# A change to a kernel

A Trainium2 kernel in raw Bass. Each change is traced through the code before it is run; then its result is given, and at the end why.

## The kernel

This version passes the check below. Parts that the changes do not touch are left out, as marked.

~~~python
from contextlib import ExitStack
from dataclasses import dataclass
import numpy as np
import concourse.bass as bass
from concourse import mybir
F32 = mybir.dt.float32
BF16 = mybir.dt.bfloat16
I32 = mybir.dt.int32
U32 = mybir.dt.uint32
ALU = mybir.AluOpType
ACT = mybir.ActivationFunctionType
AX = mybir.AxisListType
P = 128
B, S, D = 8, 256, 128
TPB = S // P
NT = B * TPB
H, HD = 16, 8
VW = HD + 1
BIG = -1.0e30
LEAST = -3.0e38
SLOTS2 = 16 * 320
# ... lines 22 to 27 stand in the diff
        self.sem, self.n = sem, n
    def credit(self, eng):
        eng.sem_inc(self.sem, self.n)
# ... lines 31 to 39 left out
    def step(self, ins):
        ins.then_inc(self.count.sem, 1)
        self.k += 1
        self.eng.wait_ge(self.count.sem, self.count.now(self.b, self.k))
# ... lines 44 to 59 left out
        def sb(name, shape, dt=F32):
            return ctx.enter_context(nc.sbuf_tensor(name, shape, dt))
# ... lines 62 to 70 left out
        self.ident = sb("ident", [P, P])
# ... lines 72 to 113 left out
def load_and_turn(nc, mem, w, dram):
    with ExitStack() as ctx:
        sems = ctx.enter_context(Semaphores(nc))
        def sb(name, shape, dt=F32):
            return ctx.enter_context(nc.sbuf_tensor(name, shape, dt))
        def sem(name):
            return sems(name)
# ... lines 121 to 142 left out
        lane, kind = sb("lane", [P, P], I32), sb("lane_kind", [P, 3, P], I32)
        slot = sb("lane_slot", [P, 2, P])
# ... lines 145 to 192 left out
        with nc.Block() as block:
            @block.sync
            def _(sp):
                sp.dma_start(mem.x[:], dram["x"].rearrange("b (t p) d -> p (b t) d", p=P)).then_inc(first, 16)
                for dst, src in lora_loads:
                    sp.dma_start(dst, src).then_inc(s_lora, 16)
                for dst, src in ctx_loads:
                    sp.dma_start(dst, src).then_inc(s_ctx, 16)
                for dst, src in rest:
                    sp.dma_start(dst, src).then_inc(s_rest, 16)
# ... lines 203 to 267 left out
            def _(pe):
                pe.wait_ge(built, 4)
                pe.wait_ge(s_lora, 16 * len(lora_loads))
                for i, (src, dst) in enumerate(turns):
# ... lines 272 to 283 left out
                    nc.tensor.transpose(psum[i % rings][0:src.shape[1], 0:r], src, mem.ident[0:r, 0:r]).then_inc(turned, 1)
            @block.scalar
            def _(act):
# ... lines 287 to 290 left out
                for i, (src, dst) in enumerate(turns):
                    if not by_dve[i]:
                        act.wait_ge(turned, i + 1)
                        nc.scalar.copy(dst, psum[i % rings][0:src.shape[1], 0:src.shape[0]]).then_inc(moved_act, 1)
            @block.vector
            def _(dve):
# ... lines 297 to 303 left out
                nc.vector.tensor_scalar(w["low4"][:], kind[:, 2, 0:1], 4.0, None, ALU.is_equal)
                for j in range(4):
                    nc.vector.tensor_scalar(w["rows4"][:, j:j + 1], kind[:, 0, 0:1], 8.0 * j, None, ALU.is_equal)
                    last = nc.vector.tensor_scalar(w["sel4"][:, j, :], slot[:, 1, :], float(j), None, ALU.is_equal)
# ... lines 308 to 313 left out
                steps.step(nc.vector.tensor_copy(w["desc"][:], w["desc_int"][:]))
                steps.step(nc.vector.tensor_copy(w["count"][:], w["count_int"][:]))
# ... lines 316 to 321 stand in the diff
                steps.step(nc.vector.tensor_scalar(w["offset"][:], w["offset"][:], 3, None, ALU.bitwise_and))
                steps.step(nc.vector.tensor_scalar(w["same"][:], w["offset"][:], 0.0, BIG, ALU.is_gt, ALU.mult))
                dve.wait_ge(s_ctx, 16 * len(ctx_loads))
                for j in range(3):
                    nc.vector.tensor_scalar(ffn_nat[:, j, :], ffn_int[:, j, :], float(np.float32(1.0 / 127.0)), None,
# ... lines 327 to 348 left out
def blanks(w):
    def rows(buffer, n, a, b):
        return buffer[0:n, a:b].rearrange("(a p) d -> p a d", p=P)
    def zeros(n):
# ... lines 353 to 361 stand in the diff
            (w["L2_ffn_w1"], dram["L2_ffn_w1"].rearrange("e d f -> d e f")),
            (w["L2_ffn_w2"], dram["L2_ffn_w2"].rearrange("e (c f) d -> f e c d", f=P)),
# ... lines 364 to 377 left out
def quad_heads(nc, mem, w, name, *, wq, wk, wv, wo, wq_rot=None, wk_rot=None, bq=None, bk=None, bv=None, bo=None,
# ... lines 379 to 381 left out
    RING = 3
# ... lines 383 to 385 left out
    with ExitStack() as ctx:
        sems = ctx.enter_context(Semaphores(nc))
        def sb(n, shape, dt=F32):
            return ctx.enter_context(nc.sbuf_tensor(f"{name}_{n}", shape, dt))
        def ps(n):
            return ctx.enter_context(nc.psum_tensor(f"{name}_{n}", [P, 512], F32))
        def sem(n):
            return sems(f"{name}_{n}")
        h = sb("h", [P, TPB, D])
        hT = sb("hT", [P, 2, S])
# ... lines 396 to 424 left out
        with nc.Block() as block:
            if loads:
                @block.sync
                def _(sp):
                    for dst, src in loads:
                        sp.dma_start(dst, src).then_inc(w["late"], 16)
                    for dst, src in clear:
                        sp.dma_start(dst, src).then_inc(w["zeroed"], 16)
            @block.gpsimd
            def _(pool):
# ... lines 435 to 444 left out
                for b in range(B):
# ... lines 446 to 462 left out
                    if biased:
# ... lines 464 to 466 left out
                        nc.gpsimd.tensor_tensor(at, at, out_bias[:].unsqueeze(1).to_broadcast([P, TPB, D]), ALU.add).then_inc(s_biased, 1)
            @block.tensor
            def _(pe):
# ... lines 470 to 488 left out
                def queries(b):
                    pe.wait_ge(s_hT, b + 1)
                    nc.tensor.matmul(psM[:, 0:S], wq, hT[:, b % 2, :], start=True, stop=True)
                    if rope:
                        nc.tensor.matmul(psM[:, S:2 * S], wq_rot, hT[:, b % 2, :], start=True, stop=True).then_inc(s_q, 1)
                    else:
                        nc.tensor.matmul(psM[:, S:2 * S], wk, source(b), start=True, stop=True).then_inc(s_q, 1)
                def keys(b):
                    pe.wait_ge(s_rq, b + 1)
                    nc.tensor.matmul(psM[:, 0:S], wk, hT[:, b % 2, :], start=True, stop=True)
                    nc.tensor.matmul(psM[:, S:2 * S], wk_rot, hT[:, b % 2, :], start=True, stop=True).then_inc(s_k, 1)
# ... lines 500 to 514 left out
                def score(m, a):
# ... lines 516 to 545 left out
                def logits(b, n, a):
# ... lines 547 to 647 left out
                for b in range(B):
                    for n in range(SLOTS):
# ... lines 650 to 654 left out
                        if i + 2 > RING:
                            pe.wait_ge(s_prob, i + 2 - RING)
# ... lines 657 to 701 left out
            def _(act):
# ... lines 703 to 709 left out
                nc.scalar.copy(wo_rows[:], psN[:, P:3 * P].rearrange("p (a n) -> p a n", a=2)).then_inc(s_rows_kept, 1)
                def keep_h(b):
# ... lines 712 to 714 left out
                    nc.scalar.copy(hT[:, b % 2, :], psM[:, 0:S]).then_inc(s_hT, 1)
                def keep_qk(b):
# ... lines 717 to 722 left out
                    for dst, at, bias, done in ((kT, psM[:, S:2 * S], bk, s_kT), (qT, psM[:, 0:S], bq, s_qT)):
                        if bias is None:
                            nc.scalar.copy(dst[:, b % 3, :], at).then_inc(done, 1)
                        else:
                            nc.scalar.activation(dst[:, b % 3, :], at, ACT.Identity, bias=w["bias_cols"][:, bias:bias + 1]).then_inc(done, 1)
                def keep_raw(b):
# ... lines 729 to 731 left out
                    nc.scalar.copy(raw[:], O).then_inc(s_raw, 1)
# ... lines 733 to 744 left out
                for b in range(B):
                    for n in range(SLOTS):
                        for a in range(2):
# ... lines 748 to 752 left out
                            nc.scalar.activation(probs[:, half, a, k, :], psL[i % RING][:], ACT.Exp, scale=scale).then_inc(s_prob, 1)
# ... lines 754 to 876 left out
def masked_heads(nc, mem, w, name, *, wo, bo, dram_mask, probs_at):
    SLOTS, ITEMS, SLOT = 8, 16, 32
    RING, PARTS = 3, 3
    SCORE_AT = ((0, 0), (0, 1), (2, 0), (2, 1), (2, 2), (2, 3), (0, 2), (0, 3))
    with ExitStack() as ctx:
        sems = ctx.enter_context(Semaphores(nc))
        def sb(n, shape, dt=F32):
            return ctx.enter_context(nc.sbuf_tensor(f"{name}_{n}", shape, dt))
        def ps(n):
            return ctx.enter_context(nc.psum_tensor(f"{name}_{n}", [P, 512], F32))
        def sem(n):
            return sems(f"{name}_{n}")
# ... lines 889 to 916 left out
        with nc.Block() as block:
            @block.sync
            def _(sp):
                for b in range(B):
                    if b >= 2:
                        sp.wait_ge(s_red, ITEMS * (b - 1))
                        sp.wait_ge(s_split, b - 1)
                    sp.dma_start(mrow[:, b % 2, :, :], dram_mask[b, 0, :, :].rearrange("(t p) k -> p t k", p=P)).then_inc(s_mask[b % 2], 16)
# ... lines 925 to 979 left out
            def _(pe):
# ... lines 981 to 998 left out
                def score(m, a):
# ... lines 1000 to 1016 left out
                def logits(b, n, a):
# ... lines 1018 to 1265 left out
def stick_heads(nc, mem, w, name, *, wq, wk, wv, wo, probs_at, scale):
# ... lines 1267 to 1269 left out
    with ExitStack() as ctx:
        sems = ctx.enter_context(Semaphores(nc))
        def sb(n, shape, dt=F32):
            return ctx.enter_context(nc.sbuf_tensor(f"{name}_{n}", shape, dt))
        def ps(n):
            return ctx.enter_context(nc.psum_tensor(f"{name}_{n}", [P, 512], F32))
        def sem(n):
            return sems(f"{name}_{n}")
        h = sb("h", [P, TPB, D])
        hT = sb("hT", [P, 2, S])
# ... lines 1280 to 1307 left out
        with nc.Block() as block:
# ... lines 1309 to 1336 left out
            def _(pe):
# ... lines 1338 to 1375 left out
                def logits(s):
# ... lines 1377 to 1642 left out
def lone_head(nc, mem, w, name, kind):
# ... lines 1644 to 1646 left out
    HB, TB = 4, 3
    with ExitStack() as ctx:
        sems = ctx.enter_context(Semaphores(nc))
        def sb(n, shape, dt=F32):
            return ctx.enter_context(nc.sbuf_tensor(f"{name}_{n}", shape, dt))
        def ps(n):
            return ctx.enter_context(nc.psum_tensor(f"{name}_{n}", [P, 512], F32))
        def sem(n):
            return sems(f"{name}_{n}")
        h, hT = sb("h", [P, HB, TPB, D]), sb("hT", [P, TB, S])
# ... lines 1657 to 1673 left out
        s_y, s_yt, s_yT, s_out, s_x = sem("y_ready"), sem("y_turned"), sem("yT_ready"), sem("out_done"), sem("x_done")
# ... lines 1675 to 1681 left out
        with nc.Block() as block:
# ... lines 1683 to 1691 left out
            def _(pe):
# ... lines 1693 to 1716 left out
                def score(b):
# ... lines 1718 to 1881 left out
            def _(dve):
# ... lines 1883 to 1925 left out
                def divide(b):
# ... lines 1927 to 1929 left out
                    nc.vector.tensor_tensor(y[:, b % 2, :, :], psO[0][:, 0:S].rearrange("p (t d) -> p t d", t=TPB),
                                            rec[:, b % 2, :].unsqueeze(2).to_broadcast([P, TPB, D]), ALU.mult).then_inc(s_y, 1)
# ... lines 1932 to 1980 left out
def normalize_and_turn(nc, mem, w, name, hT, h_all=None, router=None):
    with ExitStack() as ctx:
        sems = ctx.enter_context(Semaphores(nc))
        def sb(n, shape, dt=F32):
            return ctx.enter_context(nc.sbuf_tensor(f"{name}_{n}", shape, dt))
# ... lines 1986 to 1989 left out
        psR = ctx.enter_context(nc.psum_tensor(f"{name}_psR", [P, 512], F32))
# ... lines 1991 to 1995 left out
        with nc.Block() as block:
            @block.vector
            def _(dve):
# ... lines 1999 to 2009 left out
                def batch(b, final):
# ... lines 2011 to 2013 left out
                    if router:
                        gate, n, logits = router
# ... lines 2016 to 2021 left out
            def _(pe):
# ... lines 2023 to 2031 left out
                def batch(b, final):
                    if not final:
                        turn(b + 1)
                    if router:
                        gate, n, logits = router
# ... lines 2037 to 2045 left out
            def _(act):
                for c in (s_hT, s_all):
                    c.credit(act)
                with act.Fori(0, B) as b:
# ... lines 2050 to 2053 left out
                    nc.scalar.copy(part[:], psT[:, 0:S]).then_inc(s_hT.sem, 1)
                    act.wait_ge(s_hT.sem, s_hT.now(b, 1))
                    mem.settle(act)
                    nc.scalar.copy(hT[:, bass.ds(b * S, S)], part[:]).then_inc(s_all.sem, 1)
def experts(nc, mem, w, name, members, func, gates=None, stats=True):
# ... lines 2059 to 2066 left out
        def sb(n, shape, dt=F32):
            return ctx.enter_context(nc.sbuf_tensor(f"{name}_{n}", shape, dt))
# ... lines 2069 to 2167 left out
def turn_and_route(nc, mem, w, name, gate, n, logits, hT=None, h_all=None):
    CHUNK = 4
    CHUNKS = NT // CHUNK
    with ExitStack() as ctx:
        sems = ctx.enter_context(Semaphores(nc))
        def sb(name_, shape, dt=F32):
            return ctx.enter_context(nc.sbuf_tensor(f"{name}_{name_}", shape, dt))
        def ps(name_):
            return ctx.enter_context(nc.psum_tensor(f"{name}_{name_}", [P, 512], F32))
        def sem(name_):
            return sems(f"{name}_{name_}")
        if h_all is None:
            h_all = sb("h", [P, NT, D])
        if hT is None:
            hT = sb("hT", [P, NT * P])
# ... lines 2183 to 2185 left out
        with nc.Block() as block:
            @block.scalar
            def _(act):
# ... lines 2189 to 2192 left out
                for c in range(CHUNKS):
                    act.wait_ge(s_turned, c + 1)
                    nc.scalar.copy(hT[:, c * 512:(c + 1) * 512], psT[c][:]).then_inc(s_hT, 1)
            @block.vector
            def _(dve):
                for c in range(CHUNKS):
# ... lines 2199 to 2204 left out
                    nc.vector.tensor_tensor(h_all[:, at, :], h_all[:, at, :],
                                            mem.rstd[:, at].unsqueeze(2).to_broadcast([P, CHUNK, D]), ALU.mult).then_inc(s_h, 1)
                dve.wait_ge(s_routed, CHUNKS)
                nc.vector.tensor_copy(logits[:], psR[:, 0:NT * n].rearrange("p (t e) -> p t e", e=n)).then_inc(s_logits, 1)
# ... lines 2209 to 2223 left out
def choose_by_expert(nc, mem, w, name, logits, place, place_rows, gate_rows, E, keep):
    with ExitStack() as ctx:
        sems = ctx.enter_context(Semaphores(nc))
        def sb(n, shape, dt=F32):
            return ctx.enter_context(nc.sbuf_tensor(f"{name}_{n}", shape, dt))
        def sem(n):
            return sems(f"{name}_{n}")
# ... lines 2231 to 2233 left out
        rows, left = sb("rows", [R, S]), [sb(f"left{i}", [R, S]) for i in range(2)]
        best, mark, marked = sb("best", [R, 8]), sb("mark", [R, S]), sb("marked", [P, TPB, R])
        psR = ctx.enter_context(nc.psum_tensor(f"{name}_psR", [P, 512], F32))
# ... lines 2237 to 2239 left out
        s_mark, s_marked, s_ranked = sem("marks_ready"), sem("marks_kept"), sem("ranked")
        with nc.Block() as block:
            @block.vector
            def _(dve):
# ... lines 2244 to 2260 left out
                nc.vector.tensor_copy(marked[:], psC[:, 0:TPB * R].rearrange("p (t r) -> p t r", t=TPB)).then_inc(s_marked, 1)
                steps.step(nc.vector.tensor_tensor(gate_rows[:], mark[:], rows[:], ALU.mult))
                dve.wait_ge(s_ranked, 1)
                dve.wait_ge(s_marked, 1)
# ... lines 2265 to 2272 left out
            def _(pe):
# ... lines 2274 to 2281 left out
                pe.wait_ge(s_marked, 1)
# ... lines 2283 to 2288 left out
def chosen_experts(nc, mem, w, name, h_all, place, place_rows, gate_rows, w1, w2, spread_at, E, keep):
    CHUNKS, PAIRS = w1.shape[2] // P, B // 2
    R = B * E
    with ExitStack() as ctx:
        sems = ctx.enter_context(Semaphores(nc))
        def sb(n, shape, dt=F32):
            return ctx.enter_context(nc.sbuf_tensor(f"{name}_{n}", shape, dt))
        def ps(n):
            return ctx.enter_context(nc.psum_tensor(f"{name}_{n}", [P, 512], F32))
        def sem(n):
            return sems(f"{name}_{n}")
# ... lines 2300 to 2303 left out
        psU, psY, psB, psX = ([ps(f"{n}{i}") for i in range(2)] for n in ("psU", "psY", "psB", "psX"))
        s_pick, s_in, s_inner = sem("picked"), sem("gathered"), sem("inner_ready")
        s_up, s_hid, s_down, s_y = sem("up_done"), sem("hidden_ready"), sem("down_done"), sem("y_ready")
        s_wide, s_gate, s_put, s_out, s_x, s_bn = sem("widened"), sem("gates_wide"), sem("put_ready"), sem("out_done"), sem("x_done"), sem("stats_done")
        with nc.Block() as block:
            @block.vector
            def _(dve):
# ... lines 2311 to 2323 left out
                def add(b):
                    dve.wait_ge(s_out, b + 1)
                    xb = mem.x[:, b * TPB:(b + 1) * TPB, :]
                    nc.vector.tensor_tensor(xb, xb, psX[b % 2][:, 0:S].rearrange("p (t d) -> p t d", t=TPB), ALU.add).then_inc(s_x, 1)
# ... lines 2328 to 2347 left out
            def _(pe):
# ... lines 2349 to 2372 left out
                def down(e):
                    pe.wait_ge(s_hid, (e + 1) * CHUNKS)
                    if e >= 2:
                        pe.wait_ge(s_y, e - 1)
# ... lines 2377 to 2404 left out
                pe.wait_ge(s_y, E)
# ... lines 2406 to 2408 left out
            def _(act):
                act.preload_act_table(ACT.Gelu)
                def keep_y(e):
                    act.wait_ge(s_down, e + 1)
                    nc.scalar.copy(inner[:, e, :], psY[e % 2][:]).then_inc(s_y, 1)
                def keep_gates(i):
# ... lines 2415 to 2417 left out
                    nc.scalar.copy(wide[:, i % 2, :], psB[i % 2][:, S:2 * S]).then_inc(s_gate, 1)
                for b in range(B):
                    act.wait_ge(s_in, b + 1)
                    nc.scalar.copy(inner[:, :, b * keep:(b + 1) * keep], psX[b % 2][:].rearrange("p (e k) -> p e k", e=E)).then_inc(s_inner, 1)
# ... lines 2422 to 2440 left out
def slots_of_two(nc, mem, w, name, logits, rows, slot, E, capacity):
    with ExitStack() as ctx:
        sems = ctx.enter_context(Semaphores(nc))
        def sb(n, shape, dt=F32):
            return ctx.enter_context(nc.sbuf_tensor(f"{name}_{n}", shape, dt))
        def sem(n):
            return sems(f"{name}_{n}")
# ... lines 2448 to 2451 left out
        total, rank, at, fits = (sb(n, [P, NT, 1]) for n in ("total", "rank", "at", "fits"))
        ahead = sb("ahead", [P, NT, E])
        psR = ctx.enter_context(nc.psum_tensor(f"{name}_psR", [P, 2, NT, E], F32))
        chain, e_done, ranked, counted = sem("chain"), sem("exp_done"), sem("ranked"), sem("counted")
        with nc.Block() as block:
            @block.scalar
            def _(act):
                act.preload_act_table_set("natural_log_exp_and_others")
                nc.scalar.activation(probs[:], logits[:], ACT.Exp, scale=-1.0).then_inc(e_done, 1)
# ... lines 2461 to 2484 left out
                    steps.step(nc.vector.tensor_copy(rows[:, i, :, D], w["token"][:, i, :]))
# ... lines 2486 to 2496 left out
                    steps.step(nc.vector.tensor_tensor(at[:], at[:], w["token"][:, i, :].unsqueeze(2), ALU.subtract))
                    steps.step(nc.vector.tensor_tensor(at[:], at[:], fits[:], ALU.mult))
                    steps.step(nc.vector.tensor_tensor(at[:], at[:], w["token"][:, i, :].unsqueeze(2), ALU.add))
                    steps.step(nc.vector.tensor_scalar(slot[:, i, :], at[:, :, 0], float(E * capacity), None, ALU.add))
def slot_experts(nc, mem, w, name, rows, slot, w1, w2, packed, unpacked, E, capacity):
    PAIRS, CHUNKS = E // 2, w1.shape[2] // P
    TILES = 2 * capacity // P
    UNITS = 2 * CHUNKS
    with ExitStack() as ctx:
        sems = ctx.enter_context(Semaphores(nc))
        def sb(n, shape, dt=F32):
            return ctx.enter_context(nc.sbuf_tensor(f"{name}_{n}", shape, dt))
        def ps(n):
            return ctx.enter_context(nc.psum_tensor(f"{name}_{n}", [P, 512], F32))
        def sem(n):
            return sems(f"{name}_{n}")
        xe, xT = sb("rows", [P, 3, TILES, ROW2]), sb("rowsT", [P, 2, 2 * capacity])
        hid, y = sb("hidden", [P, 2, UNITS, capacity]), sb("y", [P, 2, TILES, D])
        side, ids = sb("side", [P, PAIRS, TILES, 2]), sb("ids", [P, PAIRS, TILES], U32)
        back_rows = sb("back_rows", [P, 2, NT, D])
        psX, psU, psY = [ps(f"psX{i}") for i in range(2)], [ps(f"psU{i}") for i in range(3)], [ps(f"psY{i}") for i in range(2)]
        s_scatter, s_load, s_store = sem("scattered"), [sem(f"rows_loaded{i}") for i in range(3)], [sem(f"y_stored{i}") for i in range(2)]
        s_turned, s_xT, s_up, s_hid, s_down, s_y = (sem(n) for n in (
# ... lines 2520 to 2522 left out
        def rows_of(buffer, c):
            return buffer[2 * capacity * c:2 * capacity * (c + 1), :].rearrange("(t p) d -> p t d", p=P)
        with nc.Block() as block:
            @block.gpsimd
            def _(pool):
                pool.wait_ge(w["zeroed"], 16 * len(blanks(w)))
                for t in range(NT):
                    for i in range(2):
                        nc.gpsimd.indirect_dma_start(packed, bass.IndirectOffsetOnAxis(ap=slot[:, i, t:t + 1], axis=0),
                                                     rows[:, i, t, :], None).then_inc(s_scatter, 16)
                for c in range(PAIRS):
                    pool.wait_ge(s_y, c + 1)
                    for t in range(TILES):
                        nc.gpsimd.indirect_dma_start(unpacked, bass.IndirectOffsetOnAxis(ap=ids[:, c, t:t + 1], axis=0),
                                                     y[:, c % 2, t, :], None).then_inc(s_store[c % 2], 16)
            @block.sync
            def _(sp):
                def load(c):
                    if c >= 3:
                        sp.wait_ge(s_turned, c - 2)
                        sp.wait_ge(s_side, c - 2)
                    sp.dma_start(xe[:, c % 3, :, :], rows_of(packed, c)).then_inc(s_load[c % 3], 16)
                sp.wait_ge(s_scatter, 16 * 2 * NT)
                for c in range(PAIRS):
                    load(c)
                for i in range(2):
                    sp.wait_ge(s_store[i], 16 * TILES * (PAIRS // 2))
                for b in range(B):
                    for i in range(2):
                        first = i * B * S + b * S
                        sp.dma_start(back_rows[:, i, b * TPB:(b + 1) * TPB, :],
                                     unpacked[first:first + S, :].rearrange("(t p) d -> p t d", p=P)).then_inc(s_back[b], 16)
            @block.tensor
            def _(pe):
# ... lines 2557 to 2563 left out
                def up(c):
                    pe.wait_ge(s_xT, c + 1)
                    for k in range(UNITS):
# ... lines 2567 to 2570 left out
                        nc.tensor.matmul(psU[u % 3][:, 0:capacity], w1[:, 2 * c + j, f * P:(f + 1) * P],
                                         xT[:, c % 2, j * capacity:(j + 1) * capacity], start=True, stop=True).then_inc(s_up, 1)
                def down(c):
                    pe.wait_ge(s_hid, UNITS * (c + 1))
                    if c >= 1:
                        pe.wait_ge(s_y, c)
# ... lines 2577 to 2613 left out
            def _(dve):
                def keep_rows(c):
# ... lines 2616 to 2619 left out
                    nc.vector.tensor_copy(side[:, c, :, :], xe[:, c % 3, :, D:ROW2]).then_inc(s_side, 1)
                    nc.vector.tensor_copy(xT[:, c % 2, 0:4 * P], psX[0][:])
                    nc.vector.tensor_copy(xT[:, c % 2, 4 * P:TILES * P], psX[1][:, 0:(TILES - 4) * P]).then_inc(s_xT, 1)
                def keep_y(c):
                    dve.wait_ge(s_down, c + 1)
                    if c >= 2:
                        dve.wait_ge(s_store[c % 2], 16 * TILES * (c // 2))
# ... lines 2627 to 2631 left out
                    last.then_inc(s_y, 1)
                def add(b):
                    dve.wait_ge(s_back[b], 16 * 2)
                    at = slice(b * TPB, (b + 1) * TPB)
                    for i in range(2):
                        nc.vector.tensor_tensor(mem.x[:, at, :], mem.x[:, at, :], back_rows[:, i, at, :], ALU.add).then_inc(s_x, 1)
# ... lines 2638 to 2650 left out
                        keep_rows(c + 1)
                    if c >= 1:
                        keep_y(c - 1)
# ... lines 2654 to 2667 stand in the diff
    ONE = every.shape[1] // (E + 1)
    UP, DOWN = FF, 2 * FF
    with ExitStack() as ctx:
        sems = ctx.enter_context(Semaphores(nc))
        def sb(n, shape, dt=F32):
            return ctx.enter_context(nc.sbuf_tensor(f"{name}_{n}", shape, dt))
        def ps(n):
            return ctx.enter_context(nc.psum_tensor(f"{name}_{n}", [P, 512], F32))
        def sem(n):
            return sems(f"{name}_{n}")
        wide = [P, NT, E]
        top, key, equal, one = sb("top", [P, NT, 1]), sb("key", [P, NT, 1]), sb("equal", wide), sb("onehot", wide)
        score, rank = sb("score", [P, NT]), sb("rank", [P, NT, 1])
        before = [sb(f"ahead{i}", [P, 8 + NT, E]) for i in range(2)]
        ends = [sb(f"ends{i}", [P, 1, 4 + E]) for i in range(2)]
        used = sb("used", [P, 1, E], I32)
# ... lines 2684 to 2690 stand in the diff
        psG, psU, psY = ([ps(f"{n}{i}") for i in range(2)] for n in ("psG", "psU", "psY"))
        psR, psX = ps("psR"), ps("psX")
        chain, e_done, s_one, s_ranked = sem("chain"), sem("exp_done"), sem("chosen"), sem("ranked")
        s_scaled, s_slot, s_offset, s_scatter = sem("rows_scaled"), sem("slots_ready"), sem("offsets_ready"), sem("scattered")
        s_load, s_store = [sem(f"rows_loaded{j}") for j in range(GROUPS)], sem("y_stored")
# ... lines 2696 to 2702 stand in the diff
        def rows_of(buffer, j):
            g = group(j)
            return buffer[P * g[0]:P * (g[-1] + 1), :].rearrange("(t p) d -> p t d", p=P)
        def down_group(i):
            return i // CHUNK
# ... lines 2708 to 2737 stand in the diff
                    at = slice(c * CHUNK, (c + 1) * CHUNK)
                    sp.dma_start(final[:, at, :], mem.x[:, at, :]).then_inc(s_out, 16)
                sp.wait_ge(s_out, 16 * CHUNKS)
            @block.tensor
            def _(pe):
                def shared_up(c):
                    for f in range(PARTS):
                        if c >= 1:
                            pe.wait_ge(s_hid, PARTS * (c - 1) + f + 1)
                        nc.tensor.matmul(psG[f][:], common[:, f * P:(f + 1) * P], hT[:, c * WIDE:(c + 1) * WIDE], start=True, stop=True)
                        nc.tensor.matmul(psU[f][:], common[:, UP + f * P:UP + (f + 1) * P], hT[:, c * WIDE:(c + 1) * WIDE], start=True, stop=True).then_inc(s_up, 1)
                def shared_down(c):
# ... lines 2750 to 2752 left out
                    for t in range(CHUNK):
                        for f in range(PARTS):
                            last = nc.tensor.matmul(psY[c % 2][:, t * D:(t + 1) * D], hid[:, c % 2, f, t * P:(t + 1) * P],
                                                    common[:, DOWN + f * D:DOWN + (f + 1) * D],
                                                    start=f == 0, stop=f == PARTS - 1)
                    last.then_inc(s_down, 1)
                def turn(j):
                    pe.wait_ge(s_load[j], 16)
# ... lines 2761 to 2767 stand in the diff
                    pe.wait_ge(s_xT, j + 1)
                    if i < 2:
# ... lines 2770 to 2772 left out
                    pe.wait_ge(s_mine, i + 1)
                    rows, own = xT[:, j % 2, k * P:(k + 1) * P], mine[:, i % RING, :]
# ... lines 2775 to 2777 left out
                        last = nc.tensor.matmul(psU[i % 2][:, f * P:(f + 1) * P], own[:, UP + f * P:UP + (f + 1) * P], rows, start=True, stop=True)
                    last.then_inc(s_tup, 1)
# ... lines 2780 to 2785 stand in the diff
                        else:
                            pe.wait_ge(s_add, CHUNKS)
                    for f in range(PARTS):
                        last = nc.tensor.matmul(psY[j % 2][:, k * D:(k + 1) * D], hid[:, i % 2, 0, f * P:(f + 1) * P],
                                                mine[:, i % RING, DOWN + f * D:DOWN + (f + 1) * D], start=f == 0, stop=f == PARTS - 1)
                    last.then_inc(s_tdown, 1)
# ... lines 2792 to 2801 left out
                for i in range(TILES + 1):
                    if i < TILES:
                        if i % CHUNK == 0 and down_group(i) + 1 < GROUPS:
                            turn(down_group(i) + 1)
                        tile_up(i)
                    if i >= 1:
# ... lines 2808 to 2813 stand in the diff
                for c in range(CHUNKS):
                    for f in range(PARTS):
                        u = PARTS * c + f
                        act.wait_ge(s_up, u + 1)
# ... lines 2818 to 2823 stand in the diff
                        if i < 2:
                            act.wait_ge(s_hid, PARTS * CHUNKS)
# ... lines 2826 to 2831 stand in the diff
                        act.wait_ge(s_tdown, i)
                        nc.scalar.copy(y[:, g[0]:g[-1] + 1, :], psY[j % 2][:, 0:len(g) * D].rearrange("p (t d) -> p t d", d=D)).then_inc(s_y, 1)
            @block.vector
            def _(dve):
# ... lines 2836 to 2843 left out
                def shared_add(c):
                    dve.wait_ge(s_down, c + 1)
# ... lines 2846 to 2853 stand in the diff
                    nc.vector.tensor_copy(xT[:, j % 2, 0:n], psX[:, 0:n]).then_inc(s_xT, 1)
                def tile_hidden(i):
                    dve.wait_ge(s_tact, i + 1)
                    if i >= 2:
                        dve.wait_ge(s_tdown, i - 1)
# ... lines 2859 to 2864 stand in the diff
                    nc.vector.memset(before[i][:, 0:8, :], 0.0)
                    last = nc.vector.memset(ends[i][:, :, 0:4], 0.0)
                steps.step(last)
                dve.wait_ge(e_done, 1)
                steps.step(nc.vector.tensor_scalar(score[:], score[:], 1.0, None, ALU.add))
                steps.step(nc.vector.reciprocal(score[:], score[:]))
# ... lines 2871 to 2877 left out
                steps.step(nc.vector.tensor_scalar(used[:], ahead[:, 7 + NT:8 + NT, :], float(P - 1), None, ALU.add))
# ... lines 2879 to 2886 left out
                steps.step(nc.vector.tensor_tensor(equal[:], equal[:], one[:], ALU.mult))
                steps.step(nc.vector.tensor_reduce(rank[:], equal[:], AX.X, ALU.add))
# ... lines 2889 to 2895 stand in the diff
                steps.step(nc.vector.tensor_reduce(expert[:], past[:], AX.X, ALU.add))
                nc.vector.tensor_scalar(offset[:], expert[:, :, 0], float(E - 1), float(ONE), ALU.min, ALU.mult).then_inc(s_offset, 1)
                for c in range(CHUNKS + 1):
                    if c < CHUNKS:
# ... lines 2900 to 2910 stand in the diff
                    dve.wait_ge(s_add, c + 1)
                    nc.vector.tensor_tensor(mem.x[:, at, :], mem.x[:, at, :], back_rows[:, at, :], ALU.add).then_inc(s_x, 1)
def decoder(nc, dram, out):
    with ExitStack() as ctx:
        def sb(name, shape, dt=F32):
            return ctx.enter_context(nc.sbuf_tensor(name, shape, dt))
        mem = Mem(nc, ctx)
# ... lines 2918 to 2939 left out
        w["offset"] = sb("offset", [P, P], I32)
        w["sel"], w["nm"] = sb("sel", [P, H, P], BF16), sb("neg_max", [P, S], BF16)
        w["rows"] = sb("head_rows", [P, H])
# ... lines 2943 to 2945 left out
        w["neg_tri"], w["neg_ones"], w["ones"], w["earlier"] = (sb(n, [P, P]) for n in ("neg_tri", "neg_ones", "ones", "earlier"))
        w["count"], w["count_int"] = sb("count_from_one", [P, GN]), sb("count_int", [P, GN], I32)
# ... lines 2948 to 2957 stand in the diff
        at, tb = w["causal"][:], w["trinity"]
        causal = Hidden(at, None, at, (at, None, at))
        trinity = Hidden(tb[:, 0, 0:P], tb[:, 1, 0:P], tb[:, 1, P:S], (tb[:, 0, 0:P], tb[:, 1, 0:P], tb[:, 1, P:S]))
        qk = float(HD) ** -0.5
        W0 = w["L0_attn_w_attn"]
        quad_heads(nc, mem, w, "L0a", wq=W0[:, 0:P], wk=W0[:, P:2 * P], wv=W0[:, 2 * P:3 * P], wo=w["L0_attn_w_proj"][:],
                   bq=0, bk=1, bv=2, bo=0, mask=causal, scale=qk, loads=first_experts(w, dram),
                   clear=blanks(w))
        quad_heads(nc, mem, w, "L0x", wq=w["L0_xattn_Wq"][:], wk=w["L0_xattn_Wk"][:], wv=w["L0_xattn_Wv"][:],
                   wo=w["L0_xattn_Wo"][:], bq=3, bk=4, bv=5, bo=1, cross=True, mask=trinity, scale=qk)
        with nc.sbuf_tensor("hT0", [P, NT * P], F32) as hT:
            normalize_and_turn(nc, mem, w, "L0n", hT)
# ... lines 2970 to 2974 left out
        with nc.sbuf_tensor("h1", [P, NT, D], F32) as h_all, nc.sbuf_tensor("logits1", [P, NT, 8], F32) as logits, \
                nc.sbuf_tensor("place1", [P, TPB, B * 8], F32) as place, nc.sbuf_tensor("place_rows1", [B * 8, S], BF16) as place_rows, \
                nc.sbuf_tensor("gate_rows1", [B * 8, S], F32) as gate_rows:
            turn_and_route(nc, mem, w, "L1n", w["L1_ffn_gate_w"][:], 8, logits, h_all=h_all)
            choose_by_expert(nc, mem, w, "L1r", logits, place, place_rows, gate_rows, 8, keep)
            chosen_experts(nc, mem, w, "L1f", h_all, place, place_rows, gate_rows, w["L1_ffn_w1"], w["L1_ffn_w2"],
# ... lines 2981 to 2985 left out
        with nc.sbuf_tensor("h2", [P, 2, NT, ROW2], F32) as rows, nc.sbuf_tensor("logits2", [P, NT, 16], F32) as logits, \
                nc.sbuf_tensor("slot2", [P, 2, NT], U32) as slot:
            turn_and_route(nc, mem, w, "L2n", w["L2_ffn_gate_w"][:], 16, logits, h_all=rows[:, 0, :, 0:D])
            slots_of_two(nc, mem, w, "L2r", logits, rows, slot, 16, capacity)
# ... lines 2990 to 2999 stand in the diff
        "L0_ffn_w_up", "L0_ffn_w_down", "L1_attn_Wq", "L1_attn_Wk", "L1_attn_Wv", "L1_attn_Wo", "L1_xattn_Wgq",
        "L1_xattn_bgq", "L1_xattn_Wgk", "L1_xattn_bgk", "L1_xattn_w_gate", "L1_xattn_b_gate", "L1_xattn_Wh",
        "L1_xattn_bh", "L1_ffn_gate_w", "L1_ffn_w1", "L1_ffn_w2", "L2_attn_Wq", "L2_attn_Wk", "L2_attn_Wv", "L2_attn_Wo",
        "L2_xattn_Wq", "L2_xattn_Wk", "L2_xattn_Wv", "L2_ffn_gate_w", "L2_ffn_w1", "L2_ffn_w2", "L3_xattn_wo_w",
        "L3_xattn_wo_b", "L3_ffn_router_w", "L3_ffn_expert_gate", "L3_ffn_expert_up", "L3_ffn_expert_down",
        "L3_ffn_shared_gate", "L3_ffn_shared_up", "L3_ffn_shared_down"]
ROPE_BASE = 10000.0
def rope_table():
    inv = (1.0 / ROPE_BASE ** (np.arange(0, HD, 2, dtype=np.float32) / HD)).astype(np.float32)
    angle = np.outer(np.arange(S, dtype=np.float32), inv).astype(np.float32)
    angle = np.concatenate([angle, angle], axis=1).T
# ... lines 3011 to 3027 left out
~~~

## The check

Each version is built for the chip and then run in the instruction-level simulator with its race detector on. The run must end, and the outputs must be finite and agree with the reference within bounds. A version can fail by a data race, a semaphore race, a deadlock, NaN or inf, wrong values, a read of memory that it has not written, or a refusal by the build. The simulator fills memory that was never written with NaN and refuses most reads of bytes that still belong to an earlier tile.

## Change 1, to the kernel above

~~~diff
--- before.py
+++ after.py
@@ -22,6 +22,7 @@
 ROWS2 = SLOTS2 + 2 * B * S
 ROW2 = P + 2
 TILES3 = B * S // P + 7
+ROW3 = P + 2
 EPS = 1e-5
 class Count:
     def __init__(self, sem, n):
@@ -316,6 +317,7 @@
                 steps.step(nc.vector.tensor_copy(w["token"][:], w["token_int"][:]))
                 steps.step(nc.vector.memset(w["blank"][:], 0.0))
                 steps.step(nc.vector.tensor_copy(w["blank"][:, :, 0], w["blank_int"][:]))
+                steps.step(nc.vector.tensor_scalar(w["blank"][:, :, 2], w["blank"][:, :, 0], float(-B * S), None, ALU.add))
                 steps.step(nc.vector.tensor_copy(w["tile_at"][:], w["tile_int"][:]))
                 steps.step(nc.vector.tensor_scalar(w["slot_int"][:], lane[:, 0:1], GN - 1, None, ALU.bitwise_and))
                 steps.step(nc.vector.tensor_scalar(w["slot_col"][:], w["slot_int"][:], 1.0, None, ALU.add))
@@ -353,9 +355,10 @@
         return w["zeros"][:].unsqueeze(1).to_broadcast([P, n // P, D])
     return [
         (rows(w["packed"], SLOTS2, 0, D), zeros(SLOTS2)),
-        (rows(w["packed"], SLOTS2, D, ROW2), w["blank"][:]),
+        (rows(w["packed"], SLOTS2, D, ROW2), w["blank"][:, :, 0:2]),
         (rows(w["unpacked"], 2 * B * S, 0, D), zeros(2 * B * S)),
         (rows(w["sorted"], TILES3 * P, 0, D), zeros(TILES3 * P)),
+        (rows(w["sorted"], TILES3 * P, D, ROW3), w["blank"][:, 0:TILES3, 2:4]),
     ]
 def last_experts(w, dram):
     return [
@@ -2654,14 +2657,14 @@
                 for b in range(B):
                     add(b)
                     stats(b)
-def one_expert(nc, mem, w, name, hT, h_all, logits, packed, unpacked, out, E):
+def one_expert(nc, mem, w, name, hT, rows, logits, packed, unpacked, out, E):
     CHUNK = 4
     CHUNKS = NT // CHUNK
     WIDE = CHUNK * P
     TILES = NT + E - 1
     GROUPS = (TILES + CHUNK - 1) // CHUNK
     FF = w["L3_ffn_gate"].shape[2]
-    RING = 3
+    RING = 4
     PARTS = FF // P
     SHIFTS = (1, 2, 4, 8)
     every = w["L3_experts"]
@@ -2684,7 +2687,8 @@
         slot = sb("slot", [P, NT], U32)
         past, expert, offset = sb("past", [P, TILES, E]), sb("expert", [P, TILES, 1]), sb("expert_offset", [P, TILES], I32)
         act_out, hid = sb("act_out", [P, 2, WIDE]), sb("hidden", [P, 2, PARTS, WIDE])
-        xe, xT, y = sb("rows", [P, TILES, D]), sb("rowsT", [P, 2, WIDE]), sb("y", [P, TILES, D])
+        xe, xT, y = sb("rows", [P, TILES, ROW3]), sb("rowsT", [P, 2, WIDE]), sb("y", [P, TILES, D])
+        ids = sb("ids", [P, TILES], U32)
         back_rows = sb("back_rows", [P, NT, D])
         mine = sb("weights", [P, RING, ONE])
         common = every[:, E * ONE:(E + 1) * ONE]
@@ -2696,7 +2700,8 @@
         s_up, s_act, s_hid, s_down, s_add = (sem(n) for n in ("up_done", "act_ready", "hidden_ready", "down_done", "shared_added"))
         s_turned, s_xT, s_back, s_x, s_out = (sem(n) for n in ("rows_turned", "rowsT_ready", "rows_back", "x_done", "stored"))
         s_tup, s_tact, s_thid, s_tdown, s_y = (sem(n) for n in ("tile_up", "tile_act", "tile_hidden", "tile_down", "y_ready"))
-        s_mine = sem("weights_copied")
+        s_mine, s_down_mine = sem("up_weights_copied"), sem("down_weights_copied")
+        s_ids, s_marked = sem("ids_ready"), sem("rows_marked")
         backs = [s_back] + [sem(f"rows_back{c}") for c in range(1, CHUNKS)]
         def group(j):
             return range(CHUNK * j, min(CHUNK * (j + 1), TILES))
@@ -2708,30 +2713,29 @@
         with nc.Block() as block:
             @block.gpsimd
             def _(pool):
+                pool.wait_ge(w["zeroed"], 16 * len(blanks(w)))
+                pool.wait_ge(s_marked, 1)
                 pool.wait_ge(s_slot, 1)
                 for t in range(NT):
                     if t % CHUNK == 0:
                         pool.wait_ge(s_scaled, t // CHUNK + 1)
                     nc.gpsimd.indirect_dma_start(packed, bass.IndirectOffsetOnAxis(ap=slot[:, t:t + 1], axis=0),
-                                                 h_all[:, t, :], None).then_inc(s_scatter, 16)
-                pool.wait_ge(s_offset, 1)
+                                                 rows[:, t, :], None).then_inc(s_scatter, 16)
                 for i in range(TILES):
-                    at = pool.value_load(offset[0:1, i:i + 1], min_val=0, max_val=(E - 1) * ONE)
-                    if i >= RING:
-                        pool.wait_ge(s_tdown, i - RING + 1)
-                    nc.gpsimd.tensor_copy(mine[:, i % RING, :], every[:, bass.ds(at, ONE)]).then_inc(s_mine, 1)
-                pool.wait_ge(s_store, 16 * GROUPS)
-                for t in range(NT):
-                    nc.gpsimd.indirect_dma_start(back_rows[:, t, :], None, unpacked,
-                                                 bass.IndirectOffsetOnAxis(ap=slot[:, t:t + 1], axis=0)).then_inc(backs[t // CHUNK], 16)
+                    if i % CHUNK == 0:
+                        pool.wait_ge(s_ids, i // CHUNK + 1)
+                        pool.wait_ge(s_y, i // CHUNK + 1)
+                    nc.gpsimd.indirect_dma_start(unpacked, bass.IndirectOffsetOnAxis(ap=ids[:, i:i + 1], axis=0),
+                                                 y[:, i, :], None).then_inc(s_store, 16)
             @block.sync
             def _(sp):
                 sp.wait_ge(s_scatter, 16 * NT)
                 for j in range(GROUPS):
                     sp.dma_start(xe[:, group(j)[0]:group(j)[-1] + 1, :], rows_of(packed, j)).then_inc(s_load[j], 16)
-                for j in range(GROUPS):
-                    sp.wait_ge(s_y, j + 1)
-                    sp.dma_start(rows_of(unpacked, j), y[:, group(j)[0]:group(j)[-1] + 1, :]).then_inc(s_store, 16)
+                sp.wait_ge(s_store, 16 * TILES)
+                for c in range(CHUNKS):
+                    sp.dma_start(back_rows[:, c * CHUNK:(c + 1) * CHUNK, :],
+                                 unpacked[c * WIDE:(c + 1) * WIDE, :].rearrange("(t p) d -> p t d", p=P)).then_inc(backs[c], 16)
                 final = out.rearrange("b (t p) d -> p (b t) d", p=P)
                 for c in range(CHUNKS):
                     sp.wait_ge(s_x, c + 1)
@@ -2761,7 +2765,7 @@
                     if j >= 1:
                         pe.wait_ge(s_xT, j)
                     for k, i in enumerate(group(j)):
-                        last = nc.tensor.transpose(psX[:, k * P:(k + 1) * P], xe[:, i, :], mem.ident[:])
+                        last = nc.tensor.transpose(psX[:, k * P:(k + 1) * P], xe[:, i, 0:D], mem.ident[:])
                     last.then_inc(s_turned, 1)
                 def tile_up(i):
                     j, k = divmod(i, CHUNK)
@@ -2780,6 +2784,7 @@
                 def tile_down(i):
                     j, k = divmod(i, CHUNK)
                     pe.wait_ge(s_thid, i + 1)
+                    pe.wait_ge(s_down_mine, i + 1)
                     if k == 0:
                         if j >= 2:
                             pe.wait_ge(s_y, j - 1)
@@ -2808,6 +2813,11 @@
                         tile_down(i - 1)
             @block.scalar
             def _(act):
+                def own_up(i):
+                    at = act.value_load(offset[0:1, i:i + 1], min_val=0, max_val=(E - 1) * ONE)
+                    if i >= RING:
+                        act.wait_ge(s_tup, i - RING + 1)
+                    nc.scalar.copy(mine[:, i % RING, 0:DOWN], every[:, bass.ds(at, DOWN)]).then_inc(s_mine, 1)
                 act.wait_ge(chain, 1)
                 nc.scalar.activation(score[:], top[:, :, 0], ACT.Exp, scale=-1.0).then_inc(e_done, 1)
                 act.preload_act_table(ACT.Silu)
@@ -2818,6 +2828,9 @@
                         if u >= 2:
                             act.wait_ge(s_hid, u - 1)
                         nc.scalar.activation(act_out[:, f, :], psG[f][:], ACT.Silu).then_inc(s_act, 1)
+                act.wait_ge(s_offset, 1)
+                for i in range(RING - 1):
+                    own_up(i)
                 for i in range(TILES + 1):
                     if i < TILES:
                         act.wait_ge(s_tup, i + 1)
@@ -2826,6 +2839,8 @@
                         else:
                             act.wait_ge(s_thid, i - 1)
                         nc.scalar.activation(act_out[:, i % 2, 0:FF], psG[i % 2][:, 0:FF], ACT.Silu).then_inc(s_tact, 1)
+                        if i + RING - 1 < TILES:
+                            own_up(i + RING - 1)
                     if i >= 1 and (i % CHUNK == 0 or i == TILES):
                         j = (i - 1) // CHUNK
                         g = group(j)
@@ -2846,8 +2861,15 @@
                     at = slice(c * CHUNK, (c + 1) * CHUNK)
                     nc.vector.tensor_tensor(mem.x[:, at, :], mem.x[:, at, :], psY[c % 2][:].rearrange("p (t d) -> p t d", d=D),
                                             ALU.add).then_inc(s_add, 1)
+                def own_down(i):
+                    at = dve.value_load(offset[0:1, i:i + 1], min_val=0, max_val=(E - 1) * ONE)
+                    if i >= RING:
+                        dve.wait_ge(s_tdown, i - RING + 1)
+                    nc.vector.tensor_copy(mine[:, i % RING, DOWN:ONE], every[:, bass.ds(at + DOWN, ONE - DOWN)]).then_inc(s_down_mine, 1)
                 def keep_rows(j):
                     dve.wait_ge(s_turned, j + 1)
+                    at = slice(group(j)[0], group(j)[-1] + 1)
+                    nc.vector.tensor_copy(ids[:, at], xe[:, at, D]).then_inc(s_ids, 1)
                     if j >= 2:
                         dve.wait_ge(s_tup, CHUNK * (j - 1))
                     n = len(group(j)) * P
@@ -2859,6 +2881,7 @@
                     else:
                         dve.wait_ge(s_down, CHUNKS)
                     nc.vector.tensor_tensor(hid[:, i % 2, 0, 0:FF], act_out[:, i % 2, 0:FF], psU[i % 2][:, 0:FF], ALU.mult).then_inc(s_thid, 1)
+                nc.vector.tensor_copy(rows[:, :, D:ROW3], w["token"][:, 0, :].unsqueeze(2).to_broadcast([P, NT, 2])).then_inc(s_marked, 1)
                 first_best(nc, steps, w, logits[:], top[:], equal[:], key[:], one[:], E)
                 dve.sem_inc(s_one, 1)
                 for i in range(2):
@@ -2889,7 +2912,7 @@
                 nc.vector.tensor_copy(slot[:], rank[:, :, 0]).then_inc(s_slot, 1)
                 for c in range(CHUNKS):
                     at = slice(c * CHUNK, (c + 1) * CHUNK)
-                    nc.vector.tensor_tensor(h_all[:, at, :], h_all[:, at, :], score[:, at].unsqueeze(2).to_broadcast([P, CHUNK, D]),
+                    nc.vector.tensor_tensor(rows[:, at, 0:D], rows[:, at, 0:D], score[:, at].unsqueeze(2).to_broadcast([P, CHUNK, D]),
                                             ALU.mult).then_inc(s_scaled, 1)
                 steps.step(nc.vector.tensor_tensor(past[:], w["tile_at"][:].unsqueeze(2).to_broadcast([P, TILES, E]),
                                                    stops.to_broadcast([P, TILES, E]), ALU.is_ge))
@@ -2900,11 +2923,16 @@
                         shared_hidden(c)
                     if c >= 1:
                         shared_add(c - 1)
+                dve.wait_ge(s_offset, 1)
+                for i in range(RING - 1):
+                    own_down(i)
                 keep_rows(0)
                 for i in range(TILES):
                     if i % CHUNK == 0 and i // CHUNK + 1 < GROUPS:
                         keep_rows(i // CHUNK + 1)
                     tile_hidden(i)
+                    if i + RING - 1 < TILES:
+                        own_down(i + RING - 1)
                 for c in range(CHUNKS):
                     at = slice(c * CHUNK, (c + 1) * CHUNK)
                     dve.wait_ge(backs[c], 16 * CHUNK)
@@ -2948,10 +2976,11 @@
         w["slot_col"], w["slot_int"] = sb("slot_column", [P, 1]), sb("slot_int", [P, 1], I32)
         w["desc"], w["desc_int"] = sb("desc", [P, 16]), sb("desc_int", [P, 16], I32)
         w["token"], w["token_int"], w["zeros"] = sb("token", [P, 2, NT]), sb("token_int", [P, 2, NT], I32), sb("zeros", [P, D])
-        w["blank"], w["blank_int"] = sb("blank_ids", [P, SLOTS2 // P, 2]), sb("blank_int", [P, SLOTS2 // P], I32)
+        w["blank"], w["blank_int"] = sb("blank_ids", [P, SLOTS2 // P, 4]), sb("blank_int", [P, SLOTS2 // P], I32)
         w["tile_at"], w["tile_int"] = sb("tile_at", [P, NT + 7]), sb("tile_int", [P, NT + 7], I32)
         w["packed"], w["unpacked"] = (nc.dram_tensor(n, (ROWS2, d), F32, kind="Internal").ap() for n, d in (("packed_rows", ROW2), ("unpacked_rows", D)))
-        w["sorted"] = nc.dram_tensor("sorted_rows", (TILES3 * P, D), F32, kind="Internal").ap()
+        w["sorted"] = nc.dram_tensor("sorted_rows", (TILES3 * P, ROW3), F32, kind="Internal").ap()
+        w["results"] = nc.dram_tensor("result_rows", (B * S + TILES3 * P, D), F32, kind="Internal").ap()
         w["zeroed"] = ctx.enter_context(nc.semaphore("rows_zeroed"))
         w["late"] = ctx.enter_context(nc.semaphore("experts_loaded"))
         load_and_turn(nc, mem, w, dram)
@@ -2990,10 +3019,10 @@
             slot_experts(nc, mem, w, "L2f", rows, slot, w["L2_ffn_w1"], w["L2_ffn_w2"], w["packed"], w["unpacked"], 16, capacity)
         lone_head(nc, mem, w, "L3a", "dilated")
         masked_heads(nc, mem, w, "L3x", wo=w["L3_xattn_wo_w"][:], bo=3, dram_mask=dram["mask_Bx1xSxS2_ff0"], probs_at=w["scores"][:])
-        with nc.sbuf_tensor("hT3", [P, NT * P], F32) as hT, nc.sbuf_tensor("h3", [P, NT, D], F32) as h_all, \
+        with nc.sbuf_tensor("hT3", [P, NT * P], F32) as hT, nc.sbuf_tensor("h3", [P, NT, ROW3], F32) as rows, \
                 nc.sbuf_tensor("logits3", [P, NT, 8], F32) as logits:
-            turn_and_route(nc, mem, w, "L3n", w["L3_ffn_router_w"][:], 8, logits, hT=hT, h_all=h_all)
-            one_expert(nc, mem, w, "L3f", hT, h_all, logits, w["sorted"], w["unpacked"][0:TILES3 * P, :], out, 8)
+            turn_and_route(nc, mem, w, "L3n", w["L3_ffn_router_w"][:], 8, logits, hT=hT, h_all=rows[:, :, 0:D])
+            one_expert(nc, mem, w, "L3f", hT, rows, logits, w["sorted"], w["results"], out, 8)
 _INS = ["x", "ctx_1024", "mask_Bx1xSxS2_ff0", "L0_attn_w_attn", "L0_attn_b_attn", "L0_attn_la_attn", "L0_attn_lb_attn",
         "L0_attn_w_proj", "L0_attn_b_proj", "L0_attn_la_proj", "L0_attn_lb_proj", "L0_xattn_Wq", "L0_xattn_bq",
         "L0_xattn_Wk", "L0_xattn_bk", "L0_xattn_Wv", "L0_xattn_bv", "L0_xattn_Wo", "L0_xattn_bo", "L0_ffn_w_gate",
~~~

### Trace

1. The diff in order.
   - `ROW3 = P + 2` = 130.
   - `blank` grows from 2 to 4 columns, and column 2 gets `blank[:, :, 0] - 2048`.
   - `blanks(w)` goes from 4 to 5 entries. The new one writes columns 128:130 of `sorted`.
   - `one_expert` takes `rows` instead of `h_all`, and `RING` goes from 3 to 4.
   - `xe` rows become 130 wide. `ids` [P, TILES] U32 is new.
   - Semaphores `s_down_mine`, `s_ids` and `s_marked` are new.
   - The Pool scatters 130-wide rows, drops the weight copies and the gather back, and scatters `y` by `ids`.
   - SP drops the store of `y` and instead loads `back_rows`, one DMA per chunk.
   - PE slices `xe` to 0:D and waits on `s_down_mine`.
   - ACT gets `own_up`; DVE gets `own_down`, the `ids` copy and the mark copy.
   - `decoder` gets `results` and a wider `sorted` and `h3`.

2. Sizes. `NT` = 8 × 2 = 16, `TILES` = 16 + 8 - 1 = 23, and `GROUPS` = 26 // 4 = 6, the last group being tiles 20 to 22. `CHUNKS` = 4 and `WIDE` = 512. `TILES3` = 23, which agrees with `TILES`. `results` has 2048 + 2944 = 4992 rows.

3. Blank ids. Is column 2 written before the DMA that sends it? The memset, the `blank_int` copy and the new subtraction are all passed through `steps.step`, each waiting for its own increment, in `load_and_turn`. The DMA leaves in the later `quad_heads` block through `clear=blanks(w)`. Column 3 keeps the memset's zero. `blank[:, 0:TILES3, 2:4]` is [128, 23, 2] and its target is [128, 23, 2], so the shapes agree. The values of `blank_int` are set in a line left out. Both waits on `w["zeroed"]` use `len(blanks(w))`, so they become 80 together.

4. Marked rows. Is every byte of `rows[:, t, :]` written before the scatter? Columns 0:128 come from `turn_and_route` and the scaling, behind `s_scaled` ≥ t // 4 + 1. Columns 128:130 come from the DVE copy of `token`, behind `s_marked` ≥ 1. Slots come behind `s_slot` ≥ 1. All three waits are on the Pool ahead of the scatter, so its source is complete.

5. Row loads. SP waits `s_scatter` ≥ 256 = 16 × 16, the full total, before loading `xe`. The scatter's row is 130 floats and `sorted` is 130 wide. The transpose takes `xe[:, i, 0:D]`, 128 × 128, legal as before.

6. Weights, upper half. ACT waits `s_offset` ≥ 1 and then calls `own_up(0..2)`, with no slot wait. At loop i = 0 it calls `own_up(3)`, into the empty slot 3. At i = 1, `own_up(4)` reuses slot 0 and waits `s_tup` ≥ 1, already met since ACT waited `s_tup` ≥ 2. At i = 19, `own_up(22)` waits `s_tup` ≥ 19, also met. `tile_up(i)` waits `s_mine` ≥ i + 1. The bytes 0:DOWN are disjoint from those of `own_down`, so the two writers do not meet.

7. Weights, lower half. `own_down(4)` is called after `tile_hidden(1)` and waits `s_tdown` ≥ 1, that is `tile_down(0)`. PE reaches `tile_down(0)` after `tile_up(1)`; it needs `s_thid` ≥ 1 and `s_down_mine` ≥ 1, both given earlier by DVE. For the last call, `own_down(22)` at i = 19, it needs `s_tdown` ≥ 19, `tile_down(18)`, which needs `s_thid` ≥ 19, already given. Does `keep_rows(5)` at i = 16 block this chain? It needs `s_turned` ≥ 6, and PE issues `turn(5)` before `tile_up(16)`. No cycle shows. With `at` at most 7 × ONE, the slice `at + DOWN` of length ONE - DOWN ends at 8 × ONE, inside `every`.

8. Scattering `y`. `keep_rows(j)` follows `s_turned` ≥ j + 1, which follows `s_load[j]`, so column D of `xe` has landed before it is copied to `ids`. For group j the Pool waits `s_ids` ≥ j + 1 and `s_y` ≥ j + 1. ACT's last copy is at i = 23, with j = 5, giving `s_y` = 6, and the Pool's last wait is 6. `s_store` ends at 16 × 23 = 368, and SP waits `16 * TILES` = 368. That count closes exactly.

9. The way back. Old producer: sixteen indirect DMAs, `backs[t // CHUNK]` raised by 16 each, so four per chunk: 64. New producer, on SP: `for c in range(CHUNKS):` with one `sp.dma_start(back_rows[:, c * CHUNK:(c + 1) * CHUNK, :], ...)` and `.then_inc(backs[c], 16)`. Each `backs[c]` therefore ends at 16.

10. Who consumes it? DVE's final loop is printed as context in the last `one_expert` hunk and is not altered: `dve.wait_ge(backs[c], 16 * CHUNK)`. For c = 0 that asks for 64 from a semaphore that reaches 16. Does anything else raise it? `backs` is `[s_back]` plus three semaphores made on the same line, and the removed Pool loop was the other printed increment. By the Trainium skill's DMA page, one copy brings its completion increment, here the 16 of `.then_inc(backs[c], 16)`, however many engines it uses, so the single DMA per chunk does not give more here. Nothing printed supplies the missing 48.

11. What follows from it. DVE stops at c = 0 before the add into `mem.x`, `s_x` stays 0, and SP stops at `sp.wait_ge(s_x, c + 1)` before storing `final`. The kernel cannot end. This holds on every schedule.

12. Remaining places. SBUF growth is about 3 KiB for one more ring slot at 768 floats (taking FF as 256 from the two `psG` banks), plus some hundreds of bytes; the total cannot be formed from what is printed. The copies by ACT and DVE are fp32 SBUF to SBUF, legal operands. Whether `h_all` still occurs in lines left out of `one_expert` cannot be seen.

13. Weighing. The ring, ids and scatter counts all close. The count on `backs[c]`, 16 raised against 64 awaited, does not, and is certain once the build succeeds. No earlier race or bad value was found in the printed lines. The forecast is a hang at the DVE's first wait on `backs[0]`.

Verdict before the run: it deadlocks (chance of passing: 3 in 100).

### Result

The version deadlocked.

~~~text
DeadlockException: Deadlock detected!
simulate(): machine quiescent with 5 timeline(s) still parked — deadlock:
  The program has branches, so an instruction said to be still to come may never run.
  Core 0: DVE is stuck at I-19762 (EventSemaphore, just before kernel.py:2940): L3f_rows_back (Sem125) is 16 and must be >= 64. Everything found on this core that adds to it has run; SP I-18369 (DMACopy, kernel.py:2737) is the last in program order.
  Core 0: PL is stuck at I-19787 (EventSemaphore, just before kernel.py:57): barrier_Pool_Activation_PE_DVE_SP_gather (Sem96) is 2 and must be >= 4. ACT I-19791 (Drain) would add 1, but comes 1 instruction after I-19779, where ACT is stuck; 5 more instructions would add to it.
  Core 0: PE is stuck at I-19781 (EventSemaphore, just after kernel.py:2794): barrier_Pool_Activation_PE_DVE_SP_release (Sem97) is 0 and must be >= 1. PL I-19788 (EventSemaphore, just before kernel.py:57) would add 4, but comes 1 instruction after I-19787, where PL is stuck; 1 more instruction would add to it.
  Core 0: ACT is stuck at I-19779 (EventSemaphore, just after kernel.py:2848): barrier_Pool_Activation_PE_DVE_SP_release (Sem97) is 0 and must be >= 1. PL I-19788 (EventSemaphore, just before kernel.py:57) would add 4, but comes 1 instruction after I-19787, where PL is stuck; 1 more instruction would add to it.
  Core 0: SP is stuck at I-18374 (DMACopy, kernel.py:2743): L3f_x_done (Sem126) is 0 and must be >= 1. DVE I-19763 (TensorTensor, kernel.py:2940) would add 1, but comes 1 instruction after I-19762, where DVE is stuck; 3 more instructions would add to it.
~~~

## Trying a fix

Steps 9 to 11 found this fault. The message puts DVE at `L3f_rows_back`, 16 where 64 is asked: one load per chunk raises `backs[c]` by 16, while the untouched wait still asks `16 * CHUNK`. `L3f_x_done` at 0 holds SP. The repair must lower the awaited count to 16.

~~~diff
--- before.py
+++ after.py
@@ -2936,5 +2936,5 @@
                 for c in range(CHUNKS):
                     at = slice(c * CHUNK, (c + 1) * CHUNK)
-                    dve.wait_ge(backs[c], 16 * CHUNK)
+                    dve.wait_ge(backs[c], 16)
                     dve.wait_ge(s_add, c + 1)
                     nc.vector.tensor_tensor(mem.x[:, at, :], mem.x[:, at, :], back_rows[:, at, :], ALU.add).then_inc(s_x, 1)
~~~

Each of the four semaphores in `backs` now reaches exactly what DVE awaits, and 16 is the full completion count of the chunk's only load, so the add reads landed rows. `s_x` then rises and SP can store. The newly reached part is the last adds, the stores and the comparison of values; a wrong row id, likely set right in left-out lines, would show only there. The other printed counts close, so a pass is expected. Chance of passing: 92 in 100.

The patched version passed the check.

The run confirms that 16 on each `backs[c]` is enough, and that the last adds, the stores and the output values pass the check; the patched version was not run on a chip. The patch cures the fault: DVE still waits for the full completion count of the chunk's one load. It adds no order and gives up no part of the change. The word "must" in the fix is too strict: one load per tile, four per chunk, would also have met the old wait. The forecast's remark on row ids rests on left-out lines, and it says so, but its "only there" is too narrow: an id that left a row of `results` unwritten could already have shown at SP's loads of `back_rows`, which ran in the failing version.

## Why change 1 failed

The deciding rule is in the Trainium skill's DMA page: one DMA brings its full completion increment once, whatever its shape, and only that full count shows that its data has landed. Before the change these lines were protected by the Pool loop, whose four indirect DMAs per chunk supplied the whole of `16 * CHUNK`. A chip would hang too, since no instruction supplies the missing 48.

The trace in hindsight. The forecast was right. Step 10 decided it, and step 11 followed the stall to SP. Step 12 is too wide where it calls the copies fp32: the `ids` copy, `nc.vector.tensor_copy(ids[:, at], xe[:, at, D])`, writes U32. The result settles the doubt in step 10 whether something unseen also raises `backs[c]`: nothing found does. The message also bears out that the waits of steps 6 to 8 can be met, since PE, ACT and Pool reached the closing barrier. Step 3 left the values of `blank_int` to left-out lines, and the pass of the patched version shows that they serve in the simulator. Step 12's doubt about `h_all` was settled when the failing version built and ran; its ring-slot size still rests on an assumed FF of 256.

To carry over. When several DMAs that raise one semaphore are merged into one, recount the total it can reach and compare it with every wait on it, including waits in unchanged lines on other engines.
